# A change to a kernel

A Trainium2 kernel in Tile for eight cores. Each change is traced through the code before it is run; then its result is given, and at the end why.

## The inputs

From the reference program:

~~~python
kernel_name = 'mk_adj_preln_d4_adj_r2_753952'
~~~

The reference program's inputs, by name, type and shape, before any split over the cores:

~~~text
x: bfloat16 [1354, 256]
adj: bfloat16 [1354, 1354]
L0_gnn_Wq: bfloat16 [256, 256]
L0_gnn_bq: bfloat16 [256]
L0_gnn_Wk: bfloat16 [256, 256]
L0_gnn_bk: bfloat16 [256]
L0_gnn_Wv: bfloat16 [256, 256]
L0_gnn_bv: bfloat16 [256]
L1_gnn_W_sa: bfloat16 [256, 256]
L1_gnn_a_sa: bfloat16 [1, 512]
L1_gnn_W_gcnb: bfloat16 [256, 256]
L1_gnn_b_gcnb: bfloat16 [256]
L1_gnn_Wa: bfloat16 [1, 512]
L1_gnn_ba: bfloat16 [1]
L1_gnn_Wb: bfloat16 [1, 512]
L1_gnn_bb: bfloat16 [1]
L2_gnn_W: bfloat16 [256, 256]
L2_gnn_b: bfloat16 [256]
L3_gnn_W: bfloat16 [256, 256]
L3_gnn_U: bfloat16 [256, 256]
~~~

## The kernel

This version passes the check below.

~~~python
import numpy as np
import ml_dtypes
import concourse.bass as bass
from concourse import mybir
BF = mybir.dt.bfloat16
F32 = mybir.dt.float32
AF = mybir.ActivationFunctionType
OP = mybir.AluOpType
AX = mybir.AxisListType
N, D, NC = 1354, 256, 8
Q = 170
NT = (96, 74)
WT = (96, 80)
NCH = (6, 5)
C0 = (0, 6)
C = 11
BIG = 1.0e30
BANKS = ((0, 3), (3, 3), (6, 3), (9, 2))
ALL = [list(range(NC))]
def input_shard_spec():
    return {}
def _slot_tables():
    pad = np.zeros((1, 5, 128), np.float32)
    p = np.arange(128)
    r, a = p // 16, p % 16
    for c in range(5):
        l = 96 + 5 * a + c
        pad[0, c, (l >= Q) | (r * Q + l >= N)] = -BIG
    diag = np.full((128, C, Q), 1000.0, np.float32)
    for i in range(Q):
        a_i, c_i = (i // 6, i % 6) if i < 96 else ((i - 96) // 5, 6 + (i - 96) % 5)
        diag[:, c_i, i] = p - a_i
    pid16 = np.repeat(16.0 * np.arange(8, dtype=np.float32), 128)[:, None]
    bf = ml_dtypes.bfloat16
    return pad.astype(bf), diag.astype(bf), pid16.astype(np.float32)
def kernel(tc, ins, outs):
    with tc.manual_schedule():
        _body(tc, ins, outs)
def _body(tc, ins, outs):
    nc = tc.nc
    out = outs[0]
    pe, dve, act, pool, sp = nc.tensor, nc.vector, nc.scalar, nc.gpsimd, nc.sync
    pad_np, diag_np, pid_np = _slot_tables()
    pad_d = nc.inline_tensor(pad_np, name="padtab")
    diag_d = nc.inline_tensor(diag_np, name="diagtab")
    pid_d = nc.inline_tensor(pid_np, name="pidtab")
    pid = sp.partition_id()
    why = "partition_id is 0..7"
    def within(v, lo, hi):
        return nc.s_assert_within(v, lo, hi, skip_runtime_bounds_check_because=why)
    row0 = sp.snap(pid * Q)
    row1 = sp.snap(pid * Q + 96)
    row2 = within(sp.snap(pid * Q + 164 - (pid // 7) * 6), 164, 1348)
    with tc.sbuf_pool(name="sb", bufs=1) as sb, tc.psum_pool(name="ps", bufs=1) as ps:
        def S(shape, dt, name):
            return sb.tile(shape, dt, name=name)
        def bank(name, dt=F32):
            return ps.tile([128, 512 if dt == F32 else 1024], dt, name=name, tag="st", bufs=4)
        def acc(name):
            return ps.tile([128, 512], F32, name=name, tag="acc", bufs=2)
        def small(name, dt=F32):
            return ps.tile([128, 512 if dt == F32 else 1024], dt, name=name, tag="sm", bufs=2)
        xt = S([96, 2, D], BF, "xt")
        sp.dma_start(out=xt[0:96, 0, :], in_=ins["x"][bass.ds(row0, 96), :])
        sp.dma_start(out=xt[0:68, 1, :], in_=ins["x"][bass.ds(row1, 68), :])
        sp.dma_start(out=xt[68:74, 1, :], in_=ins["x"][bass.ds(row2, 6), :])
        W = {}
        def wtile(nm):
            W[nm] = S([128, 2, D], BF, nm + "_s")
        def loadw(nm, eng):
            if nm not in W:
                wtile(nm)
            eng.dma_start(out=W[nm][:], in_=ins[nm][:, :].rearrange("(k p) f -> p k f", p=128))
        def loadr(nm, n, eng):
            W[nm] = S([1, n], BF, nm + "_s")
            src = ins[nm]
            src = src[:].unsqueeze(0) if len(src.shape) == 1 else src[:, :]
            eng.dma_start(out=W[nm][:], in_=src)
        loadw("L0_gnn_Wq", act)
        loadw("L0_gnn_Wk", act)
        warm_src = S([128, 512], BF, "warm_src")
        dve.memset(warm_src[:], 0.0)
        warm_act = S([1, 2], F32, "warm_act")
        act.activation(warm_act[:, 0:1], warm_src[0:1, 0:1], AF.Exp)
        def warm(n, cols=512):
            w = acc("warm")
            for _ in range(n):
                pe.matmul(w[:, 0:cols], warm_src[:, 0:128], warm_src[:, 0:cols], start=True, stop=True)
        loadw("L0_gnn_Wv", act)
        loadr("L0_gnn_bq", D, act)
        loadr("L0_gnn_bv", D, act)
        padr = S([1, 5, 128], BF, "padr")
        act.dma_start(out=padr[:], in_=pad_d[:, :, :])
        ident = S([128, 128], BF, "ident")
        onesb = S([128, 176], BF, "onesb")
        mhalf = S([128, 2], F32, "mhalf")
        pool.memset(onesb[:], 1.0)
        pool.affine_select(ident[:], onesb[:, 0:128], pattern=[[-1, 128]], compare_op=OP.is_equal,
                           fill=0.0, base=0, channel_multiplier=1)
        pool.memset(mhalf[:], -0.5)
        adjn = S([96, 2, NC * Q], BF, "adjn")
        pool.memset(adjn[:, :, N:NC * Q], 0.0)
        adj = ins["adj"]
        sp.dma_start(out=adjn[0:96, 0, 0:N], in_=adj[bass.ds(row0, 96), :])
        sp.dma_start(out=adjn[0:68, 1, 0:N], in_=adj[bass.ds(row1, 68), :])
        sp.dma_start(out=adjn[68:74, 1, 0:N], in_=adj[bass.ds(row2, 6), :])
        loadw("L1_gnn_W_sa", sp)
        loadr("L1_gnn_a_sa", 512, sp)
        loadr("L1_gnn_Wa", 512, sp)
        loadr("L1_gnn_Wb", 512, sp)
        loadr("L1_gnn_ba", 1, sp)
        loadr("L1_gnn_bb", 1, sp)
        pid16 = S([128, 1], F32, "pid16")
        sp.dma_start(out=pid16[:], in_=pid_d[bass.ds(sp.snap(pid * 128), 128), :])
        hn = [S([96, 2, D], BF, f"hn{i}") for i in range(6)]
        yn = S([96, 2, D], BF, "yn")
        ht = {i: S([128, 2, 176], BF, f"ht{i}") for i in (0, 1, 3)}
        gv0 = [S([128, NCH[t], 258], BF, f"gva{t}") for t in range(2)]
        gh1 = [S([128, NCH[t], D], BF, f"ghb{t}") for t in range(2)]
        gh2 = [S([128, NCH[t], D], BF, f"ghc{t}") for t in range(2)]
        gv3 = [S([128, NCH[t], D], BF, f"gvd{t}") for t in range(2)]
        gt0 = [S([128, 2, NC, WT[t]], BF, f"gta{t}") for t in range(2)]
        gt3 = [S([128, 2, NC, WT[t]], BF, f"gtd{t}") for t in range(2)]
        go = [S([NT[t], NC, D], BF, f"go{t}") for t in range(2)]
        gs = [S([66, NC, WT[t]], BF, f"gs{t}") for t in range(2)]
        srow = S([65, 2, 176], BF, "srow")
        mrow = S([66, Q], BF, "mrow")
        wlr = S([128, 2, 2, 65], BF, "wlr")
        adjb = [S([96, 2, NC, WT[t]], BF, f"adjb{t}") for t in range(2)]
        pool.memset(ht[0][:, :, Q:176], 0.0)
        for t in range(2):
            pool.memset(gv0[t][:, :, 256:257], 1.0)
        pool.memset(adjb[1][:, 0, :, 74:80], 0.0)
        pool.memset(adjb[1][:, 1, :, 74:80], 0.0)
        warm(6)
        shared = [g[:, :, 0:D] for g in gv0] + [g[:] for g in gh1 + gh2 + gv3 + gt0 + gt3 + go] + [g[64:66] for g in gs]
        with tc.collective(replica_groups=ALL, sems=16, shared_outs=shared) as cc:
            sem = list(cc.sems)
            nsem = [0]
            def send(dst, src, pattern, acquire, **sizes):
                s = sem[nsem[0]]
                nsem[0] += 1
                kw = {"sizes": sizes} if sizes else {}
                inc = cc.remote_dma_broadcast_einops(dst, src, remote_sem=s, repeat=pattern, **kw)
                return (s, inc, acquire)
            def arrive(*tokens):
                for s, inc, acquire in tokens:
                    cc.wait_inc(s, inc, acquire=acquire)
            def send_rows(g, h, t):
                w = WT[t]
                return send(g[t][:, :, 0:D], h[0:w, t, :], "R (a c) f -> S (R a) c f", [g[t][:, :, 0:D]],
                            a=16, c=NCH[t])
            def send_t(g, h, t):
                return send(g[t][:], h[:, :, t * 96:t * 96 + WT[t]], "R p k f -> S p k R f", [g[t][:]])
            def key_t(g, k, c):
                t = 0 if c < 6 else 1
                return g[t][:, k].rearrange("p r f -> p (r f)")[:, c - C0[t]::NCH[t]]
            def key_n(g, c):
                t = 0 if c < 6 else 1
                return g[t][:, c - C0[t]]
            def layernorm(i, src, pre, post):
                st, mv, ve, rs, xc = [], [], [], [], []
                for t in range(2):
                    st.append(S([96, 6], F32, f"st{i}{t}"))
                    mv.append(S([96, 2], F32, f"mv{i}{t}"))
                    ve.append(S([96, 1], F32, f"ve{i}{t}"))
                    rs.append(S([96, 1], F32, f"rs{i}{t}"))
                    xc.append(S([96, D], F32, f"xc{i}{t}"))
                def stats(t):
                    dve.bn_stats(st[t][0:NT[t]], src[0:NT[t], t, :])
                def rstd(t):
                    n = NT[t]
                    dve.bn_aggr(mv[t][0:n], st[t][0:n])
                    dve.tensor_scalar(ve[t][0:n], mv[t][0:n, 1:2], 1e-5, None, OP.add)
                    pool.tensor_tensor(rs[t][0:n], ve[t][0:n], mhalf[0:n, 0:1], OP.pow)
                def center(t):
                    n = NT[t]
                    dve.tensor_scalar(xc[t][0:n], src[0:n, t, :], mv[t][0:n, 0:1], 0.0, OP.subtract, OP.max)
                pre(0)
                stats(0)
                rstd(0)
                pre(1)
                center(0)
                stats(1)
                act.mul(hn[i][0:96, 0, :], xc[0][:], rs[0][:])
                post(0)
                rstd(1)
                center(1)
                dve.tensor_scalar(hn[i][0:74, 1, :], xc[1][0:74], rs[1][0:74], None, OP.mult)
                post(1)
            def transpose_own(i, t, eng):
                n = NT[t]
                pt = small(f"pt{i}{t}", BF)
                v = pt[:, 0:192].rearrange("p (k f) -> p k f", k=2)
                for k in range(2):
                    pe.transpose(v[:, k, 0:n], hn[i][0:n, t, k * 128:k * 128 + 128], ident[0:n, 0:n])
                dst = ht[i][:, :, t * 96:t * 96 + n]
                if eng is act:
                    act.copy(dst, v[:, :, 0:n])
                else:
                    dve.tensor_copy(dst, v[:, :, 0:n])
            def col_of(row_ap, n, p, off):
                for j in range(n):
                    pe.matmul(p[:, off + j:off + j + 1], row_ap[:, j * 128:(j + 1) * 128], onesb[0:1, 0:1],
                              start=True, stop=True, skip_group_check=True)
            def transpose_w(w, dst, tag):
                p = small(tag, BF)
                v = p[:, 0:512].rearrange("p (k f) -> p k f", k=2)
                for dk in range(2):
                    for ek in range(2):
                        pe.transpose(v[:, dk, ek * 128:ek * 128 + 128], w[:, ek, dk * 128:dk * 128 + 128], ident[:])
                act.copy(dst[:], v)
            def matw(lw, rw, dst, scale, tag):
                p = acc(tag)
                v = p[:].rearrange("p (k f) -> p k f", k=2)
                for dk in range(2):
                    for ek in range(2):
                        pe.matmul(v[:, dk, :], lw[:, ek, dk * 128:dk * 128 + 128], rw[:, ek, :],
                                  start=(dk == 0 and ek == 0), stop=(dk == 1 and ek == 1), skip_group_check=True)
                act.mul(dst[:], v, scale)
            def queries(m, hT, tag, bias=None):
                p = acc(tag)
                v = p[:, 0:2 * Q].rearrange("p (k f) -> p k f", k=2)
                for mk in range(2):
                    for k in range(2):
                        pe.matmul(v[:, mk, :], m[:, k, mk * 128:mk * 128 + 128], hT[:, k, 0:Q],
                                  start=(mk == 0 and k == 0), stop=(mk == 1 and k == 1), skip_group_check=True)
                g = S([128, 2, Q], BF, tag + "s")
                if bias is not None:
                    for mk in range(2):
                        dve.tensor_scalar(g[:, mk, :], v[:, mk, :], bias[:, mk:mk + 1], None, OP.add)
                else:
                    dve.tensor_copy(g[:], v)
                return g
            def own_rows(hT, w, dst, t, tag, eng, bias=None):
                n = NT[t]
                p = small(tag)
                if bias is not None:
                    pe.matmul(p[0:n, 0:D], onesb[0:1, 0:n], bias[:, :], start=True, stop=False, skip_group_check=True)
                for k in range(2):
                    pe.matmul(p[0:n, 0:D], hT[:, k, t * 96:t * 96 + n], w[:, k, :],
                              start=(k == 0 and bias is None), stop=(k == 1), skip_group_check=True)
                if eng is act:
                    act.copy(dst[0:n, t, :], p[0:n, 0:D])
                else:
                    dve.tensor_copy(dst[0:n, t, :], p[0:n, 0:D])
            Wq, Wk = W["L0_gnn_Wq"], W["L0_gnn_Wk"]
            m0 = S([128, 2, D], BF, "m0")
            matw(Wq, Wk, m0, 1.0 / 16.0, "m0p")
            wvT = S([128, 2, D], BF, "wvT")
            bqc = S([128, 2], BF, "bqc")
            c0 = S([128, 2], F32, "c0")
            e_t0, e_h1, e_h2, e_t3 = [], [], [], []
            def post0(t):
                if t == 0:
                    transpose_w(W["L0_gnn_Wv"], wvT, "wvp")
                transpose_own(0, t, act if t == 0 else dve)
                e_t0.append(send_t(gt0, ht[0], t))
                if t == 0:
                    bqp = small("bqp")
                    col_of(W["L0_gnn_bq"], 2, bqp, 0)
                    act.copy(bqc[:], bqp[:, 0:2])
                    c0p = small("c0p")
                    for m in range(2):
                        for k in range(2):
                            pe.matmul(c0p[:, m:m + 1], Wk[:, k, m * 128:m * 128 + 128], bqc[:, k:k + 1],
                                      start=(m == 0 and k == 0), stop=(m == 1 and k == 1), skip_group_check=True)
                    act.mul(c0[:], c0p[:, 0:2], 1.0 / 16.0)
            layernorm(0, xt, lambda t: None, post0)
            pool.memset(hn[4][64:96, 1, :], 0.0)
            own_rows(ht[0], wvT, hn[4], 0, "v0p", act, W["L0_gnn_bv"])
            e_v0 = send_rows(gv0, hn[4], 0)
            own_rows(ht[0], wvT, hn[4], 1, "v1p", act, W["L0_gnn_bv"])
            e_v1 = send_rows(gv0, hn[4], 1)
            late = ("L1_gnn_W_gcnb", "L2_gnn_W", "L3_gnn_W", "L3_gnn_U")
            for nm in late:
                wtile(nm)
                pool.memset(W[nm][:, 0, 0:1], 0.0)
            adjc = S([128, 11, 176], BF, "adjc")
            pool.memset(adjc[:, :, 0:6], 0.0)
            pool.memset(adjc[:, :, 170:176], 1.0)
            pool.memset(adjc[:, 10, :], 0.0)
            diagt = S([128, C, Q], BF, "diagt")
            pool.memset(diagt[:, 0, 0:1], 0.0)
            loadw("L1_gnn_W_gcnb", sp)
            loadr("L1_gnn_b_gcnb", D, sp)
            loadr("L2_gnn_b", D, sp)
            sp.dma_start(out=diagt[:], in_=diag_d[:, :, :])
            o7 = sp.snap((pid // 7) * 6)
            dst0 = within(sp.snap(6 - o7), 0, 6)
            colv = adj[:, bass.ds(within(sp.snap(row0 - o7), 0, 1184), Q)]
            sp.dma_start(out=adjc[:, 0:10, bass.ds(dst0, Q)],
                         in_=colv[0:1280, :].rearrange("(c p) i -> p c i", p=128))
            sp.dma_start(out=adjc[0:74, 10, bass.ds(dst0, Q)], in_=colv[1280:1354, :])
            for nm in late[1:]:
                loadw(nm, sp)
            for i in range(1, 4):
                pool.memset(hn[i][64:96, 1, :], 0.0)
            pool.memset(hn[5][64:96, 1, :], 0.0)
            pool.memset(yn[64:96, 1, :], 0.0)
            pool.memset(ht[3][:, :, Q:176], 0.0)
            for t in range(2):
                pool.memset(gs[t][0:64], 0.0)
                pool.memset(gs[t][0:1], 1.0)
                pool.memset(gs[t][32:33], 1.0)
            pool.memset(srow[64:65], 0.0)
            pool.memset(mrow[:], 0.0)
            pool.memset(mrow[64:66, :], 1.0)
            pool.memset(wlr[:], 0.0)
            for t in range(2):
                n = NT[t]
                v = adjn[0:n, t, :].rearrange("p (r f) -> p r f", r=NC)
                dve.tensor_copy(adjb[0][0:n, t], v[:, :, 0:96])
                dve.tensor_copy(adjb[1][0:n, t, :, 0:74], v[:, :, 96:Q])
            g0 = queries(m0, ht[0], "g0", c0)
            adjt = S([128, C, Q], BF, "adjt")
            for grp, (c_, nch) in enumerate(BANKS):
                pt = bank(f"adjp{grp}", BF)
                for j in range(nch):
                    kt = 0 if c_ + j < 6 else 1
                    for t in range(2):
                        n = NT[t]
                        src = adjb[kt][0:n, t].rearrange("p r f -> p (r f)")[:, c_ + j - C0[kt]::NCH[kt]]
                        pe.transpose(pt[:, j * Q + t * 96:j * Q + t * 96 + n], src, ident[0:n, 0:n])
                d = adjt[:, c_:c_ + nch, :]
                s = pt[:, 0:nch * Q].rearrange("p (c f) -> p c f", f=Q)
                if grp % 2 == 0:
                    act.copy(d, s)
                else:
                    dve.tensor_copy(d, s)
            ident2 = S([128, 128], BF, "ident2")
            dve.tensor_scalar(ident2[:], ident[:], 2.0, None, OP.mult)
            def prefill(tag, lhs, rhs, pads):
                banks = []
                for b, (c_, nch) in enumerate(BANKS):
                    st = bank(f"{tag}{b}")
                    banks.append(st)
                    pe.matmul(st[:, 0:nch * Q], lhs[:], rhs[:, c_:c_ + nch, :],
                              start=True, stop=False, skip_group_check=True)
                    if pads and b >= 2:
                        for j in range(nch):
                            pe.matmul(st[:, j * Q:(j + 1) * Q], padr[:, c_ + j - 6, :], onesb[0:1, 0:Q],
                                      start=False, stop=False, skip_group_check=True)
                return banks
            def scores(i, banks, g, gt):
                pm = S([128, 4, Q], BF, f"pm{i}")
                pmc = S([128, Q], BF, f"pmc{i}")
                for b, (c_, nch) in enumerate(BANKS):
                    st = banks[b]
                    for j in range(nch):
                        for k in range(2):
                            pe.matmul(st[:, j * Q:(j + 1) * Q], key_t(gt, k, c_ + j), g[:, k, :],
                                      start=False, stop=(j == nch - 1 and k == 1), skip_group_check=True)
                    dve.tensor_reduce(pm[:, b, :], st[:, 0:nch * Q].rearrange("p (c f) -> p f c", f=Q), AX.X, OP.max)
                    if b == 1:
                        dve.tensor_tensor(pmc[:], pm[:, 0, :], pm[:, 1, :], OP.max)
                    if b >= 2:
                        dve.tensor_tensor(pmc[:], pmc[:], pm[:, b, :], OP.max)
                return pmc
            def neg_max(i, pmc):
                pt = small(f"pmt{i}", BF)
                v = pt[0:96, 0:256].rearrange("p (t f) -> p t f", t=2)
                nm = S([96, 2], BF, f"nm{i}")
                for t in range(2):
                    n = NT[t]
                    pe.transpose(v[0:n, t, :], pmc[:, t * 96:t * 96 + n], ident[:])
                for t in range(2):
                    n = NT[t]
                    dve.tensor_reduce(nm[0:n, t:t + 1], v[0:n, t, :], AX.X, OP.max, negate=True)
                return nm
            def exps(i, banks, nm):
                et = S([128, C, Q], BF, f"et{i}")
                for b, (c_, nch) in enumerate(BANKS):
                    w = banks[b][:, 0:nch * Q].rearrange("p (c f) -> p c f", f=Q)
                    for t in range(2):
                        n = NT[t]
                        pe.matmul(w[:, :, t * 96:t * 96 + n], nm[0:n, t:t + 1].to_broadcast([n, 128]),
                                  ident[0:n, 0:n].unsqueeze(1).to_broadcast([n, nch, n]),
                                  start=False, stop=(t == 1), skip_group_check=True)
                    act.activation(et[:, c_:c_ + nch, :], w, AF.Exp)
                return et
            def rowsum_into(p, et, chunks):
                for c in chunks:
                    for t in range(2):
                        n = NT[t]
                        pe.matmul(p[0:n, t:t + 1], et[:, c, t * 96:t * 96 + n], onesb[:, 0:1],
                                  start=(c == 0 and t == 0), stop=(c == C - 1), skip_group_check=True)
            def values(tag, g, wts, width, between=None):
                o = [acc(f"{tag}{t}") for t in range(2)]
                for b, (c_, nch) in enumerate(BANKS):
                    for c in range(c_, c_ + nch):
                        for t in range(2):
                            n = NT[t]
                            pe.matmul(o[t][0:n, 0:width], wts[:, c, t * 96:t * 96 + n], key_n(g, c)[:, 0:width],
                                      start=(c == 0), stop=(c == C - 1), skip_group_check=True)
                    if between is not None:
                        between(b, c_, nch)
                return o
            def gather_t(g, et, p, chunks):
                for c in chunks:
                    for k in range(2):
                        pe.matmul(p[k][:, 0:Q], key_n(g, c)[:, k * 128:k * 128 + 128], et[:, c, :],
                                  start=(c == 0), stop=(c == C - 1), skip_group_check=True)
            def evac(p, name):
                u = S([128, 2, Q], BF, name)
                act.copy(u[:, 0, :], p[0][:, 0:Q])
                dve.tensor_copy(u[:, 1, :], p[1][:, 0:Q])
                return u
            def project(u, w, tag, t, bias=None):
                p = bank(tag)
                n = NT[t]
                if bias is not None:
                    pe.matmul(p[0:n, 0:D], onesb[0:1, 0:n], bias[:, :], start=True, stop=False, skip_group_check=True)
                for k in range(2):
                    pe.matmul(p[0:n, 0:D], u[:, k, t * 96:t * 96 + n], w[:, k, :],
                              start=(bias is None and k == 0), stop=(k == 1), skip_group_check=True)
                return p
            sb0 = prefill("s0b", ident2, adjt, True)
            arrive(*e_t0)
            pmc0 = scores(0, sb0, g0, gt0)
            wsT = S([128, 2, D], BF, "wsT")
            transpose_w(W["L1_gnn_W_sa"], wsT, "wsp")
            cols_p = small("colsp")
            col_of(W["L1_gnn_a_sa"], 4, cols_p, 0)
            col_of(W["L1_gnn_Wa"], 4, cols_p, 4)
            col_of(W["L1_gnn_Wb"], 4, cols_p, 8)
            wcol = S([128, 3, 4], BF, "wcol")
            act.copy(wcol[:], cols_p[:, 0:12].rearrange("p (w j) -> p w j", w=3))
            warm(3)
            nm0 = neg_max(0, pmc0)
            et0 = exps(0, sb0, nm0)
            wlr_p = small("wlrp")
            for lr in range(2):
                for m in range(2):
                    for k in range(2):
                        pe.matmul(wlr_p[:, lr * 2 + m:lr * 2 + m + 1], wsT[:, k, m * 128:m * 128 + 128],
                                  wcol[:, 0, lr * 2 + k:lr * 2 + k + 1], start=(k == 0), stop=(k == 1), skip_group_check=True)
            whl = S([128, 2, 4], BF, "whl")
            dve.tensor_copy(whl[:, 0, :], wlr_p[:, 0:4])
            dve.tensor_tensor(whl[:, 1, :], wlr_p[:, 0:4], whl[:, 0, :], OP.subtract)
            dve.tensor_copy(wlr[:, :, :, 0], whl[:, :, 0:2])
            dve.tensor_copy(wlr[:, :, :, 32], whl[:, :, 0:2])
            dve.tensor_copy(wlr[:, :, :, 64], whl[:, :, 2:4])
            gb_r = S([1, 2], BF, "gb_r")
            dve.tensor_copy(gb_r[:, 0:1], W["L1_gnn_ba"][:])
            dve.tensor_copy(gb_r[:, 1:2], W["L1_gnn_bb"][:])
            wg = S([128, 4, 2], BF, "wg")
            dve.tensor_copy(wg[:], wcol[:, 1:3, :].rearrange("p w j -> p j w"))
            m1 = S([128, C, Q], BF, "m1")
            dve.tensor_scalar(m1[:], adjt[:], 0.0, BIG, OP.is_equal, OP.mult)
            at = S([128, C, Q], BF, "at")
            dve.tensor_scalar(at[:], adjt[:], 0.0, None, OP.not_equal)
            ac = S([128, 11, 176], BF, "ac")
            dve.tensor_scalar(ac[:], adjc[:], 0.0, None, OP.not_equal)
            arrive(e_v0, e_v1)
            o0 = values("o0", gv0, et0, 257)
            rd0 = S([96, 2], F32, "rd0")
            x1 = S([96, 2, D], F32, "x1")
            for t in range(2):
                dve.reciprocal(rd0[0:NT[t], t:t + 1], o0[t][0:NT[t], 256:257])
            def pre1(t):
                n = NT[t]
                dve.scalar_tensor_tensor(x1[0:n, t, :], o0[t][0:n, 0:D], rd0[0:n, t:t + 1], xt[0:n, t, :], OP.mult, OP.add)
            def post1(t):
                e_h1.append(send_rows(gh1, hn[1], t))
                transpose_own(1, t, act)
            rsum = small("rsum")
            rowsum_into(rsum, at, range(C))
            w3T = S([128, 2, D], BF, "w3T")
            transpose_w(W["L3_gnn_W"], w3T, "w3p")
            t1T = S([128, 2, D], BF, "t1T")
            matw(W["L3_gnn_U"], w3T, t1T, 1.0, "t1p")
            m3 = S([128, 2, D], BF, "m3")
            matw(t1T, w3T, m3, 1.0, "m3p")
            rsum_s = S([96, 2], F32, "rsum_s")
            for t in range(2):
                act.copy(rsum_s[0:NT[t], t:t + 1], rsum[0:NT[t], t:t + 1])
            warm(4)
            layernorm(1, x1, pre1, post1)
            slr_p = small("slrp")
            for hl in range(2):
                for k in range(2):
                    pe.matmul(slr_p[0:65, 0:Q], wlr[:, hl, k, :], ht[1][:, k, 0:Q],
                              start=(hl == 0 and k == 0), stop=(hl == 1 and k == 1))
            dve.tensor_copy(srow[64:65, 0, 0:Q], slr_p[64:65, 0:Q])
            dve.tensor_tensor(srow[64:65, 1, 0:Q], slr_p[64:65, 0:Q], srow[64:65, 0, 0:Q], OP.subtract)
            e_s = [send(gs[t][64:66], srow[64:65, :, t * 96:t * 96 + WT[t]], "R p h f -> S (p h) R f", [gs[t][64:66]])
                   for t in range(2)]
            dve.tensor_copy(mrow[0:33, :], slr_p[0:33, 0:Q])
            dve.tensor_tensor(mrow[32:33, :], slr_p[32:33, 0:Q], mrow[32:33, :], OP.subtract)
            vb = prefill("vb", ident, m1, False)
            x1h = S([96, 2, D], F32, "x1h")
            for t in range(2):
                n = NT[t]
                pool.tensor_scalar(x1h[0:n, t, :], x1[0:n, t, :], 0.5, None, OP.add)
            s3 = S([128, C, Q], BF, "s3")
            dve.scalar_tensor_tensor(s3[:], diagt[:], pid16[:, 0:1], adjt[:], OP.is_equal, OP.add)
            warm(4)
            tt_p = [acc("ttp0"), acc("ttp1")]
            arrive(e_h1[0])
            gather_t(gh1, adjt, tt_p, range(0, 6))
            arrive(e_s[0], e_s[1])
            ea = S([128, C, Q], F32, "ea")
            eb = S([128, C, Q], F32, "eb")
            et1 = S([128, C, Q], BF, "et1")
            vv = []
            for b, (c_, nch) in enumerate(BANKS):
                st = vb[b]
                for j in range(nch):
                    kt = 0 if c_ + j < 6 else 1
                    gsv = gs[kt][:].rearrange("k r f -> k (r f)")
                    pe.matmul(st[:, j * Q:(j + 1) * Q], gsv[:, c_ + j - C0[kt]::NCH[kt]], mrow[:],
                              start=False, stop=(j == nch - 1), skip_group_check=True)
                vv.append(st[:, 0:nch * Q].rearrange("p (c f) -> p c f", f=Q))
            def span(x, b):
                c_, nch = BANKS[b]
                return x[:, c_:c_ + nch, :]
            def lmul(b, eng):
                if eng is act:
                    act.mul(span(ea, b), vv[b], 0.01)
                else:
                    dve.tensor_scalar(span(ea, b), vv[b], 0.01, None, OP.mult)
            def lmax(b):
                dve.tensor_tensor(span(eb, b), vv[b], span(ea, b), OP.max)
            def lexp(b):
                act.activation(span(et1, b), span(eb, b), AF.Exp, scale=-1.0)
            lmul(0, act)
            lmul(2, dve)
            lmul(1, act)
            lmul(3, act)
            lmax(0)
            lexp(0)
            lmax(1)
            lexp(1)
            lmax(2)
            arrive(e_h1[1])
            gather_t(gh1, adjt, tt_p, range(6, C))
            tt = S([128, 2, Q], BF, "tts")
            act.copy(tt[:, 0, :], tt_p[0][:, 0:Q])
            act.copy(tt[:, 1, :], tt_p[1][:, 0:Q])
            lexp(2)
            lmax(3)
            lexp(3)
            u_p = [acc("u1p0"), acc("u1p1")]
            den1 = small("den1")
            gather_t(gh1, et1, u_p, range(0, 3))
            rowsum_into(den1, et1, range(0, 3))
            gate_p = small("gatep")
            for t in range(2):
                n = NT[t]
                o = gate_p[0:n, t * 2:t * 2 + 2]
                pe.matmul(o, onesb[0:1, 0:n], gb_r[:], start=(t == 0), stop=False, skip_group_check=True)
                for k in range(2):
                    pe.matmul(o, ht[1][:, k, t * 96:t * 96 + n], wg[:, 2 + k, :], start=False, stop=False, skip_group_check=True)
                for k in range(2):
                    pe.matmul(o, tt[:, k, t * 96:t * 96 + n], wg[:, k, :], start=False, stop=(k == 1), skip_group_check=True)
            gth = S([96, 4], F32, "gth")
            for t in range(2):
                n = NT[t]
                act.activation(gth[0:n, 2 * t:2 * t + 2], gate_p[0:n, 2 * t:2 * t + 2], AF.Tanh, scale=0.5)
                dve.tensor_scalar(gth[0:n, 2 * t:2 * t + 2], gth[0:n, 2 * t:2 * t + 2], 0.5, 0.5, OP.mult, OP.add)
            gather_t(gh1, et1, u_p, range(3, 6))
            rowsum_into(den1, et1, range(3, 6))
            yb = S([96, 2, D], F32, "yb")
            pb = bank("pb")
            first = True
            for t in range(2):
                n = NT[t]
                pe.matmul(pb[0:n, t * D:t * D + D], onesb[0:1, 0:n], W["L1_gnn_b_gcnb"][:, :], start=first, stop=False, skip_group_check=True)
                first = False
                for k in range(2):
                    pe.matmul(pb[0:n, t * D:t * D + D], tt[:, k, t * 96:t * 96 + n], W["L1_gnn_W_gcnb"][:, k, :],
                              start=False, stop=(k == 1), skip_group_check=True)
            for t in range(2):
                n = NT[t]
                dve.tensor_scalar(yb[0:n, t, :], pb[0:n, t * D:t * D + D], gth[0:n, 2 * t + 1:2 * t + 2], None, OP.mult)
            gather_t(gh1, et1, u_p, range(6, 9))
            rowsum_into(den1, et1, range(6, 9))
            rowsum_into(den1, et1, range(9, C))
            gather_t(gh1, et1, u_p, range(9, C))
            u1 = evac(u_p, "u1s")
            ca = S([96, 2], F32, "ca")
            for t in range(2):
                n = NT[t]
                dve.tensor_scalar(ca[0:n, t:t + 1], den1[0:n, t:t + 1], 1e-5, None, OP.add)
            for t in range(2):
                n = NT[t]
                dve.reciprocal(ca[0:n, t:t + 1], ca[0:n, t:t + 1])
            for t in range(2):
                n = NT[t]
                dve.tensor_tensor(ca[0:n, t:t + 1], ca[0:n, t:t + 1], gth[0:n, 2 * t:2 * t + 1], OP.mult)
            y1 = S([96, 2, D], F32, "y1")
            th = S([96, 2, D], F32, "th")
            x2 = S([96, 2, D], F32, "x2")
            pa = [project(u1, W["L1_gnn_W_sa"], f"pa{t}", t) for t in range(2)]
            for t in range(2):
                n = NT[t]
                dve.scalar_tensor_tensor(y1[0:n, t, :], pa[t][0:n, 0:D], ca[0:n, t:t + 1], yb[0:n, t, :], OP.mult, OP.add)
                act.activation(th[0:n, t, :], y1[0:n, t, :], AF.Tanh, scale=0.5)
            def pre2(t):
                n = NT[t]
                dve.scalar_tensor_tensor(x2[0:n, t, :], th[0:n, t, :], 0.5, x1h[0:n, t, :], OP.mult, OP.add)
            def post2(t):
                e_h2.append(send_rows(gh2, hn[2], t))
            warm(3)
            deg_p = small("degp")
            for c in range(11):
                for t in range(2):
                    n = NT[t]
                    pe.matmul(deg_p[0:n, t:t + 1], ac[:, c, 6 + t * 96:6 + t * 96 + n], onesb[:, 0:1],
                              start=(c == 0 and t == 0), stop=(c == 10), skip_group_check=True)
            b2p = small("b2p")
            pe.matmul(b2p[0:96, 0:D], onesb[0:1, 0:96], W["L2_gnn_b"][:, :], start=True, stop=True)
            warm(8)
            layernorm(2, x2, pre2, post2)
            rdeg = S([96, 2], F32, "rdeg")
            rb = S([96, 2], F32, "rb")
            for t in range(2):
                dve.reciprocal(rdeg[0:NT[t], t:t + 1], deg_p[0:NT[t], t:t + 1])
            for t in range(2):
                n = NT[t]
                dve.tensor_tensor(rb[0:n, t:t + 1], rsum_s[0:n, t:t + 1], rdeg[0:n, t:t + 1], OP.mult)
            x2b = S([96, 2, D], F32, "x2b")
            for t in range(2):
                n = NT[t]
                dve.scalar_tensor_tensor(x2b[0:n, t, :], b2p[0:n, 0:D], rb[0:n, t:t + 1], x2[0:n, t, :], OP.mult, OP.add)
            nb3 = S([128, C, Q], BF, "nb3")
            dve.tensor_scalar(nb3[:], s3[:], 0.0, -BIG, OP.is_le, OP.mult)
            warm(8)
            u2_p = [acc("u2p0"), acc("u2p1")]
            arrive(e_h2[0])
            gather_t(gh2, at, u2_p, range(0, 6))
            arrive(e_h2[1])
            gather_t(gh2, at, u2_p, range(6, C))
            u2 = evac(u2_p, "u2s")
            o2 = [project(u2, W["L2_gnn_W"], f"o2{t}", t) for t in range(2)]
            x3 = S([96, 2, D], F32, "x3")
            def pre3(t):
                n = NT[t]
                dve.scalar_tensor_tensor(x3[0:n, t, :], o2[t][0:n, 0:D], rdeg[0:n, t:t + 1], x2b[0:n, t, :], OP.mult, OP.add)
            def post3(t):
                transpose_own(3, t, act if t == 0 else dve)
                e_t3.append(send_t(gt3, ht[3], t))
            warm(9)
            layernorm(3, x3, pre3, post3)
            W3 = W["L3_gnn_W"]
            g3 = queries(m3, ht[3], "g3")
            own_rows(ht[3], W3, hn[5], 0, "v30p", act)
            e_v30 = send_rows(gv3, hn[5], 0)
            own_rows(ht[3], W3, hn[5], 1, "v31p", act)
            e_v31 = send_rows(gv3, hn[5], 1)
            sb3 = prefill("s3b", ident, nb3, False)
            warm(3)
            arrive(*e_t3)
            pmc3 = scores(3, sb3, g3, gt3)
            warm(5)
            nm3 = neg_max(3, pmc3)
            et3 = exps(3, sb3, nm3)
            es3 = S([128, C, Q], BF, "es3")
            for b in range(4):
                dve.tensor_tensor(span(es3, b), span(et3, b), span(s3, b), OP.mult)
            den3 = small("den3")
            arrive(e_v30, e_v31)
            o3 = [acc(f"o3{t}") for t in range(2)]
            for b, (c_, nch) in enumerate(BANKS):
                rowsum_into(den3, et3, range(c_, c_ + nch))
                for c in range(c_, c_ + nch):
                    for t in range(2):
                        n = NT[t]
                        pe.matmul(o3[t][0:n, 0:D], es3[:, c, t * 96:t * 96 + n], key_n(gv3, c)[:, 0:D],
                                  start=(c == 0), stop=(c == C - 1), skip_group_check=True)
            rd3 = S([96, 2], F32, "rd3")
            for t in range(2):
                n = NT[t]
                dve.reciprocal(rd3[0:n, t:t + 1], den3[0:n, t:t + 1])
            e_y = []
            for t in range(2):
                n = NT[t]
                dve.scalar_tensor_tensor(yn[0:n, t, :], o3[t][0:n, 0:D], rd3[0:n, t:t + 1], x3[0:n, t, :], OP.mult, OP.add)
                e_y.append(send(go[t][:], yn[0:n, t, :], "R p f -> S p R f", [go[t][:]]))
            lo, hi = 0, 96
            for t in range(2):
                arrive(e_y[t])
                sp.dma_start(out=out[0:1190, :].rearrange("(r l) f -> l r f", l=Q)[lo:hi], in_=go[t][:, 0:7, :])
                last = 96 if t == 0 else 68
                act.dma_start(out=out[1190 + lo:1190 + lo + last, :], in_=go[t][0:last, 7, :])
                lo, hi = 96, Q
~~~

## The check

Each version is built for the chip and then run in the instruction-level simulator with its race detector on. The run must end, and the outputs must be finite and agree with the reference within bounds. A version can fail by a data race, a semaphore race, a deadlock, NaN or inf, wrong values, a read of memory that it has not written, or a refusal by the build. The simulator fills memory that was never written with NaN and refuses most reads of bytes that still belong to an earlier tile. Tile gives a tile its slot at its first write; tiles of one tag take their slots in the order in which the code first writes them, while other ready work may be reordered; a deadlock over slots is found when the kernel is built.

## Change 1, to the kernel above

~~~diff
--- before.py
+++ after.py
@@ -20,12 +20,12 @@
 def input_shard_spec():
     return {}
 def _slot_tables():
-    pad = np.zeros((1, 5, 128), np.float32)
+    pad = np.zeros((128, 5), np.float32)
     p = np.arange(128)
     r, a = p // 16, p % 16
     for c in range(5):
         l = 96 + 5 * a + c
-        pad[0, c, (l >= Q) | (r * Q + l >= N)] = -BIG
+        pad[(l >= Q) | (r * Q + l >= N), c] = -BIG
     diag = np.full((128, C, Q), 1000.0, np.float32)
     for i in range(Q):
         a_i, c_i = (i // 6, i % 6) if i < 96 else ((i - 96) // 5, 6 + (i - 96) % 5)
@@ -87,10 +87,6 @@
             for _ in range(n):
                 pe.matmul(w[:, 0:cols], warm_src[:, 0:128], warm_src[:, 0:cols], start=True, stop=True)
         loadw("L0_gnn_Wv", act)
-        loadr("L0_gnn_bq", D, act)
-        loadr("L0_gnn_bv", D, act)
-        padr = S([1, 5, 128], BF, "padr")
-        act.dma_start(out=padr[:], in_=pad_d[:, :, :])
         ident = S([128, 128], BF, "ident")
         onesb = S([128, 176], BF, "onesb")
         mhalf = S([128, 2], F32, "mhalf")
@@ -98,12 +94,18 @@
         pool.affine_select(ident[:], onesb[:, 0:128], pattern=[[-1, 128]], compare_op=OP.is_equal,
                            fill=0.0, base=0, channel_multiplier=1)
         pool.memset(mhalf[:], -0.5)
+        ident2 = S([128, 128], BF, "ident2")
+        dve.tensor_scalar(ident2[:], ident[:], 2.0, None, OP.mult)
         adjn = S([96, 2, NC * Q], BF, "adjn")
         pool.memset(adjn[:, :, N:NC * Q], 0.0)
         adj = ins["adj"]
         sp.dma_start(out=adjn[0:96, 0, 0:N], in_=adj[bass.ds(row0, 96), :])
         sp.dma_start(out=adjn[0:68, 1, 0:N], in_=adj[bass.ds(row1, 68), :])
         sp.dma_start(out=adjn[68:74, 1, 0:N], in_=adj[bass.ds(row2, 6), :])
+        loadr("L0_gnn_bq", D, sp)
+        loadr("L0_gnn_bv", D, sp)
+        padc = S([128, 5], BF, "padc")
+        sp.dma_start(out=padc[:], in_=pad_d[:, :])
         loadw("L1_gnn_W_sa", sp)
         loadr("L1_gnn_a_sa", 512, sp)
         loadr("L1_gnn_Wa", 512, sp)
@@ -130,6 +132,7 @@
         pool.memset(ht[0][:, :, Q:176], 0.0)
         for t in range(2):
             pool.memset(gv0[t][:, :, 256:257], 1.0)
+        pool.memset(hn[4][64:96, 1, :], 0.0)
         pool.memset(adjb[1][:, 0, :, 74:80], 0.0)
         pool.memset(adjb[1][:, 1, :, 74:80], 0.0)
         warm(6)
@@ -158,7 +161,7 @@
             def key_n(g, c):
                 t = 0 if c < 6 else 1
                 return g[t][:, c - C0[t]]
-            def layernorm(i, src, pre, post):
+            def layernorm(i, src, pre, post, mid=None):
                 st, mv, ve, rs, xc = [], [], [], [], []
                 for t in range(2):
                     st.append(S([96, 6], F32, f"st{i}{t}"))
@@ -183,11 +186,17 @@
                 center(0)
                 stats(1)
                 act.mul(hn[i][0:96, 0, :], xc[0][:], rs[0][:])
-                post(0)
+                send0 = post(0)
                 rstd(1)
+                if send0:
+                    send0()
                 center(1)
+                if mid:
+                    mid()
                 dve.tensor_scalar(hn[i][0:74, 1, :], xc[1][0:74], rs[1][0:74], None, OP.mult)
-                post(1)
+                send1 = post(1)
+                if send1:
+                    send1()
             def transpose_own(i, t, eng):
                 n = NT[t]
                 pt = small(f"pt{i}{t}", BF)
@@ -251,24 +260,30 @@
             bqc = S([128, 2], BF, "bqc")
             c0 = S([128, 2], F32, "c0")
             e_t0, e_h1, e_h2, e_t3 = [], [], [], []
+            adjt = S([128, C, Q], BF, "adjt")
+            def adj_blocks(t):
+                n = NT[t]
+                v = adjn[0:n, t, :].rearrange("p (r f) -> p r f", r=NC)
+                dve.tensor_copy(adjb[0][0:n, t], v[:, :, 0:96])
+                dve.tensor_copy(adjb[1][0:n, t, :, 0:74], v[:, :, 96:Q])
             def post0(t):
+                transpose_own(0, t, act)
                 if t == 0:
-                    transpose_w(W["L0_gnn_Wv"], wvT, "wvp")
-                transpose_own(0, t, act if t == 0 else dve)
-                e_t0.append(send_t(gt0, ht[0], t))
-                if t == 0:
-                    bqp = small("bqp")
-                    col_of(W["L0_gnn_bq"], 2, bqp, 0)
-                    act.copy(bqc[:], bqp[:, 0:2])
-                    c0p = small("c0p")
-                    for m in range(2):
-                        for k in range(2):
-                            pe.matmul(c0p[:, m:m + 1], Wk[:, k, m * 128:m * 128 + 128], bqc[:, k:k + 1],
-                                      start=(m == 0 and k == 0), stop=(m == 1 and k == 1), skip_group_check=True)
-                    act.mul(c0[:], c0p[:, 0:2], 1.0 / 16.0)
-            layernorm(0, xt, lambda t: None, post0)
-            pool.memset(hn[4][64:96, 1, :], 0.0)
-            own_rows(ht[0], wvT, hn[4], 0, "v0p", act, W["L0_gnn_bv"])
+                    own_rows(ht[0], wvT, hn[4], 0, "v0p", act, W["L0_gnn_bv"])
+                return lambda: e_t0.append(send_t(gt0, ht[0], t))
+            bqp = small("bqp")
+            col_of(W["L0_gnn_bq"], 2, bqp, 0)
+            transpose_w(W["L0_gnn_Wv"], wvT, "wvp")
+            act.copy(bqc[:], bqp[:, 0:2])
+            c0p = small("c0p")
+            for m in range(2):
+                for k in range(2):
+                    pe.matmul(c0p[:, m:m + 1], Wk[:, k, m * 128:m * 128 + 128], bqc[:, k:k + 1],
+                              start=(m == 0 and k == 0), stop=(m == 1 and k == 1), skip_group_check=True)
+            act.mul(c0[:], c0p[:, 0:2], 1.0 / 16.0)
+            warm(2)
+            layernorm(0, xt, lambda t: None, post0, lambda: adj_blocks(0))
+            adj_blocks(1)
             e_v0 = send_rows(gv0, hn[4], 0)
             own_rows(ht[0], wvT, hn[4], 1, "v1p", act, W["L0_gnn_bv"])
             e_v1 = send_rows(gv0, hn[4], 1)
@@ -307,13 +322,7 @@
             pool.memset(mrow[:], 0.0)
             pool.memset(mrow[64:66, :], 1.0)
             pool.memset(wlr[:], 0.0)
-            for t in range(2):
-                n = NT[t]
-                v = adjn[0:n, t, :].rearrange("p (r f) -> p r f", r=NC)
-                dve.tensor_copy(adjb[0][0:n, t], v[:, :, 0:96])
-                dve.tensor_copy(adjb[1][0:n, t, :, 0:74], v[:, :, 96:Q])
             g0 = queries(m0, ht[0], "g0", c0)
-            adjt = S([128, C, Q], BF, "adjt")
             for grp, (c_, nch) in enumerate(BANKS):
                 pt = bank(f"adjp{grp}", BF)
                 for j in range(nch):
@@ -328,19 +337,17 @@
                     act.copy(d, s)
                 else:
                     dve.tensor_copy(d, s)
-            ident2 = S([128, 128], BF, "ident2")
-            dve.tensor_scalar(ident2[:], ident[:], 2.0, None, OP.mult)
             def prefill(tag, lhs, rhs, pads):
                 banks = []
                 for b, (c_, nch) in enumerate(BANKS):
                     st = bank(f"{tag}{b}")
                     banks.append(st)
+                    padded = pads and b >= 2
+                    if padded:
+                        pe.matmul(st[:, 0:nch * Q], ident[:], padc[:, c_ - 6:c_ - 6 + nch].unsqueeze(2).to_broadcast([128, nch, Q]),
+                                  start=True, stop=False, skip_group_check=True)
                     pe.matmul(st[:, 0:nch * Q], lhs[:], rhs[:, c_:c_ + nch, :],
-                              start=True, stop=False, skip_group_check=True)
-                    if pads and b >= 2:
-                        for j in range(nch):
-                            pe.matmul(st[:, j * Q:(j + 1) * Q], padr[:, c_ + j - 6, :], onesb[0:1, 0:Q],
-                                      start=False, stop=False, skip_group_check=True)
+                              start=not padded, stop=False, skip_group_check=True)
                 return banks
             def scores(i, banks, g, gt):
                 pm = S([128, 4, Q], BF, f"pm{i}")
@@ -426,7 +433,7 @@
             col_of(W["L1_gnn_Wb"], 4, cols_p, 8)
             wcol = S([128, 3, 4], BF, "wcol")
             act.copy(wcol[:], cols_p[:, 0:12].rearrange("p (w j) -> p w j", w=3))
-            warm(3)
+            warm(4)
             nm0 = neg_max(0, pmc0)
             et0 = exps(0, sb0, nm0)
             wlr_p = small("wlrp")
@@ -466,16 +473,10 @@
                 transpose_own(1, t, act)
             rsum = small("rsum")
             rowsum_into(rsum, at, range(C))
-            w3T = S([128, 2, D], BF, "w3T")
-            transpose_w(W["L3_gnn_W"], w3T, "w3p")
-            t1T = S([128, 2, D], BF, "t1T")
-            matw(W["L3_gnn_U"], w3T, t1T, 1.0, "t1p")
-            m3 = S([128, 2, D], BF, "m3")
-            matw(t1T, w3T, m3, 1.0, "m3p")
             rsum_s = S([96, 2], F32, "rsum_s")
             for t in range(2):
                 act.copy(rsum_s[0:NT[t], t:t + 1], rsum[0:NT[t], t:t + 1])
-            warm(4)
+            warm(7)
             layernorm(1, x1, pre1, post1)
             slr_p = small("slrp")
             for hl in range(2):
@@ -495,10 +496,14 @@
                 pool.tensor_scalar(x1h[0:n, t, :], x1[0:n, t, :], 0.5, None, OP.add)
             s3 = S([128, C, Q], BF, "s3")
             dve.scalar_tensor_tensor(s3[:], diagt[:], pid16[:, 0:1], adjt[:], OP.is_equal, OP.add)
-            warm(4)
             tt_p = [acc("ttp0"), acc("ttp1")]
             arrive(e_h1[0])
             gather_t(gh1, adjt, tt_p, range(0, 6))
+            arrive(e_h1[1])
+            gather_t(gh1, adjt, tt_p, range(6, C))
+            tt = S([128, 2, Q], BF, "tts")
+            act.copy(tt[:, 0, :], tt_p[0][:, 0:Q])
+            act.copy(tt[:, 1, :], tt_p[1][:, 0:Q])
             arrive(e_s[0], e_s[1])
             ea = S([128, C, Q], F32, "ea")
             eb = S([128, C, Q], F32, "eb")
@@ -524,6 +529,26 @@
                 dve.tensor_tensor(span(eb, b), vv[b], span(ea, b), OP.max)
             def lexp(b):
                 act.activation(span(et1, b), span(eb, b), AF.Exp, scale=-1.0)
+            gate_p = small("gatep")
+            for t in range(2):
+                n = NT[t]
+                o = gate_p[0:n, t * 2:t * 2 + 2]
+                pe.matmul(o, onesb[0:1, 0:n], gb_r[:], start=(t == 0), stop=False, skip_group_check=True)
+                for k in range(2):
+                    pe.matmul(o, ht[1][:, k, t * 96:t * 96 + n], wg[:, 2 + k, :], start=False, stop=False, skip_group_check=True)
+                for k in range(2):
+                    pe.matmul(o, tt[:, k, t * 96:t * 96 + n], wg[:, k, :], start=False, stop=(k == 1), skip_group_check=True)
+            yb = S([96, 2, D], F32, "yb")
+            pb = small("pb")
+            first = True
+            for t in range(2):
+                n = NT[t]
+                pe.matmul(pb[0:n, t * D:t * D + D], onesb[0:1, 0:n], W["L1_gnn_b_gcnb"][:, :], start=first, stop=False, skip_group_check=True)
+                first = False
+                for k in range(2):
+                    pe.matmul(pb[0:n, t * D:t * D + D], tt[:, k, t * 96:t * 96 + n], W["L1_gnn_W_gcnb"][:, k, :],
+                              start=False, stop=(k == 1), skip_group_check=True)
+            warm(4)
             lmul(0, act)
             lmul(2, dve)
             lmul(1, act)
@@ -533,47 +558,23 @@
             lmax(1)
             lexp(1)
             lmax(2)
-            arrive(e_h1[1])
-            gather_t(gh1, adjt, tt_p, range(6, C))
-            tt = S([128, 2, Q], BF, "tts")
-            act.copy(tt[:, 0, :], tt_p[0][:, 0:Q])
-            act.copy(tt[:, 1, :], tt_p[1][:, 0:Q])
             lexp(2)
             lmax(3)
             lexp(3)
+            gth = S([96, 4], F32, "gth")
+            for t in range(2):
+                n = NT[t]
+                act.activation(gth[0:n, 2 * t:2 * t + 2], gate_p[0:n, 2 * t:2 * t + 2], AF.Tanh, scale=0.5)
+                dve.tensor_scalar(gth[0:n, 2 * t:2 * t + 2], gth[0:n, 2 * t:2 * t + 2], 0.5, 0.5, OP.mult, OP.add)
+            for t in range(2):
+                n = NT[t]
+                dve.tensor_scalar(yb[0:n, t, :], pb[0:n, t * D:t * D + D], gth[0:n, 2 * t + 1:2 * t + 2], None, OP.mult)
             u_p = [acc("u1p0"), acc("u1p1")]
-            den1 = small("den1")
+            den1 = bank("den1")
             gather_t(gh1, et1, u_p, range(0, 3))
             rowsum_into(den1, et1, range(0, 3))
-            gate_p = small("gatep")
-            for t in range(2):
-                n = NT[t]
-                o = gate_p[0:n, t * 2:t * 2 + 2]
-                pe.matmul(o, onesb[0:1, 0:n], gb_r[:], start=(t == 0), stop=False, skip_group_check=True)
-                for k in range(2):
-                    pe.matmul(o, ht[1][:, k, t * 96:t * 96 + n], wg[:, 2 + k, :], start=False, stop=False, skip_group_check=True)
-                for k in range(2):
-                    pe.matmul(o, tt[:, k, t * 96:t * 96 + n], wg[:, k, :], start=False, stop=(k == 1), skip_group_check=True)
-            gth = S([96, 4], F32, "gth")
-            for t in range(2):
-                n = NT[t]
-                act.activation(gth[0:n, 2 * t:2 * t + 2], gate_p[0:n, 2 * t:2 * t + 2], AF.Tanh, scale=0.5)
-                dve.tensor_scalar(gth[0:n, 2 * t:2 * t + 2], gth[0:n, 2 * t:2 * t + 2], 0.5, 0.5, OP.mult, OP.add)
             gather_t(gh1, et1, u_p, range(3, 6))
             rowsum_into(den1, et1, range(3, 6))
-            yb = S([96, 2, D], F32, "yb")
-            pb = bank("pb")
-            first = True
-            for t in range(2):
-                n = NT[t]
-                pe.matmul(pb[0:n, t * D:t * D + D], onesb[0:1, 0:n], W["L1_gnn_b_gcnb"][:, :], start=first, stop=False, skip_group_check=True)
-                first = False
-                for k in range(2):
-                    pe.matmul(pb[0:n, t * D:t * D + D], tt[:, k, t * 96:t * 96 + n], W["L1_gnn_W_gcnb"][:, k, :],
-                              start=False, stop=(k == 1), skip_group_check=True)
-            for t in range(2):
-                n = NT[t]
-                dve.tensor_scalar(yb[0:n, t, :], pb[0:n, t * D:t * D + D], gth[0:n, 2 * t + 1:2 * t + 2], None, OP.mult)
             gather_t(gh1, et1, u_p, range(6, 9))
             rowsum_into(den1, et1, range(6, 9))
             rowsum_into(den1, et1, range(9, C))
@@ -602,16 +603,17 @@
                 dve.scalar_tensor_tensor(x2[0:n, t, :], th[0:n, t, :], 0.5, x1h[0:n, t, :], OP.mult, OP.add)
             def post2(t):
                 e_h2.append(send_rows(gh2, hn[2], t))
-            warm(3)
-            deg_p = small("degp")
+            deg_p = bank("degp")
             for c in range(11):
                 for t in range(2):
                     n = NT[t]
                     pe.matmul(deg_p[0:n, t:t + 1], ac[:, c, 6 + t * 96:6 + t * 96 + n], onesb[:, 0:1],
                               start=(c == 0 and t == 0), stop=(c == 10), skip_group_check=True)
-            b2p = small("b2p")
+            b2p = bank("b2p")
             pe.matmul(b2p[0:96, 0:D], onesb[0:1, 0:96], W["L2_gnn_b"][:, :], start=True, stop=True)
-            warm(8)
+            w3T = S([128, 2, D], BF, "w3T")
+            transpose_w(W["L3_gnn_W"], w3T, "w3p")
+            warm(3)
             layernorm(2, x2, pre2, post2)
             rdeg = S([96, 2], F32, "rdeg")
             rb = S([96, 2], F32, "rb")
@@ -626,7 +628,11 @@
                 dve.scalar_tensor_tensor(x2b[0:n, t, :], b2p[0:n, 0:D], rb[0:n, t:t + 1], x2[0:n, t, :], OP.mult, OP.add)
             nb3 = S([128, C, Q], BF, "nb3")
             dve.tensor_scalar(nb3[:], s3[:], 0.0, -BIG, OP.is_le, OP.mult)
-            warm(8)
+            t1T = S([128, 2, D], BF, "t1T")
+            matw(W["L3_gnn_U"], w3T, t1T, 1.0, "t1p")
+            m3 = S([128, 2, D], BF, "m3")
+            matw(t1T, w3T, m3, 1.0, "m3p")
+            warm(3)
             u2_p = [acc("u2p0"), acc("u2p1")]
             arrive(e_h2[0])
             gather_t(gh2, at, u2_p, range(0, 6))
@@ -639,9 +645,9 @@
                 n = NT[t]
                 dve.scalar_tensor_tensor(x3[0:n, t, :], o2[t][0:n, 0:D], rdeg[0:n, t:t + 1], x2b[0:n, t, :], OP.mult, OP.add)
             def post3(t):
-                transpose_own(3, t, act if t == 0 else dve)
-                e_t3.append(send_t(gt3, ht[3], t))
-            warm(9)
+                transpose_own(3, t, act)
+                return lambda: e_t3.append(send_t(gt3, ht[3], t))
+            warm(8)
             layernorm(3, x3, pre3, post3)
             W3 = W["L3_gnn_W"]
             g3 = queries(m3, ht[3], "g3")
@@ -650,7 +656,6 @@
             own_rows(ht[3], W3, hn[5], 1, "v31p", act)
             e_v31 = send_rows(gv3, hn[5], 1)
             sb3 = prefill("s3b", ident, nb3, False)
-            warm(3)
             arrive(*e_t3)
             pmc3 = scores(3, sb3, g3, gt3)
             warm(5)
~~~

### Trace

1. Hunks in order.
- `_slot_tables`: `pad` becomes [128,5], partition by chunk.
- The loads of `L0_gnn_bq` and `L0_gnn_bv` move from act to sp; `padr` gives way to `padc` [128,5], loaded on sp.
- `ident2` moves up, on DVE after `affine_select`.
- The memset of `hn[4][64:96, 1, :]` moves up.
- `layernorm` gains `mid` and calls what `post` returns, `send0` and `send1`.
- `adjt` is declared early; `adj_blocks` replaces the later copy loop; `post0` is rewritten; the bq, Wv and c0 work (tag "sm": bqp, wvp, c0p) goes before layernorm 0; `warm(2)` (tag "acc") is added.
- `prefill` puts a pad matmul first in banks 2 and 3.
- `w3T`, `t1T`, `m3` move from before layernorm 1 to around layernorm 2; warm counts change.
- `arrive(e_h1[1])`, its gather and `tt` go ahead of `arrive(e_s…)`.
- `gatep` and `pb` go ahead of the leaky/exp work; `pb` goes from "st" to "sm"; `den1`, `degp`, `b2p` go from "sm" to "st".
- `post3` evacuates on act and returns a lambda.

2. Pad table. `pad[(l >= Q) | (r * Q + l >= N), c] = -BIG` uses a 128-entry mask and an integer column, so row p of column c holds the value that `pad[0, c, p]` held. The inline tensor is [128,5] and `act.dma_start(out=padr…)` becomes `sp.dma_start(out=padc[:], in_=pad_d[:, :])`, with matching shapes. No printed line still uses `padr`.

3. Pad matmul. For b=2, c_=6 and nch=3: `padc[:, 0:3]` broadcast to [128,3,170] gives 510 columns. For b=3, c_=9: `padc[:, 3:5]`, 340 columns. Identity stationary yields padc[p,c] in each column; zero times -1e30 remains finite. This has `start=True` over exactly the columns that the adjacency matmul then adds to with `start=not padded`, that is False. Is the clear repeated anywhere? No: banks 0 and 1 take True on the adjacency matmul, and each bank has one first clear. The Trainium skill's PSUM page says a later matmul without that flag adds where the bit is set, which the full-width first matmul did. Both operands are bf16 in SBUF, at most 512 columns. `sb3` passes pads=False and is unchanged. A pad score is still about -1e30, whose exponential is 0.

4. Does `ident2` on DVE block something? It reads `ident`, written by pool after `memset(onesb)`; pool waits for no DVE work there. It closes at once: the prefill that reads `ident2` comes far later.

5. Early "sm" slots (two). bqp takes slot A, wvp B, c0p needs one of them. A is freed by `act.copy(bqc[:], bqp[:, 0:2])`, which on act stands after the copy of wvp. That copy needs only PE transposes issued before c0p. Then pt00 takes bqp's slot (freed), v0p takes c0p's (freed by `act.mul(c0…)`), pt01 takes pt00's, v1p v0p's. Each evacuation precedes in code the reuse. No cycle.

6. Sources for `post0`. `own_rows(ht[0], wvT, hn[4], 0 …)` reads `wvT`, written by `transpose_w` before layernorm 0, `ht[0]` columns 0:96, written one line earlier, and `L0_gnn_bv`, loaded on sp. `c0` is written before `queries(m0, ht[0], "g0", c0)`. `hn[4]` rows 74:80 of t=1, sent by `send_rows` with w=80, come from the memset of 64:96, which now precedes the copy into 0:74; program order gives the copy the last word.

7. Lambdas and semaphores. `send0 = post(0)` runs `send_t` once; t is post's parameter, not a loop variable, so each closure keeps its own value. `post1` and `post2` return None and still send inside. Sends: 2 t0, 2 v0, 2 h1, 2 s, 2 h2, 2 t3, 2 v3, 2 y, in total 16, against `sems=16`. Each token has its own semaphore, so reordered waits cannot be met by another increment. `e_t0` is filled t=0 then 1 before `arrive(*e_t0)`.

8. Could deferring a send let its source be overwritten? `ht[0][…0:96]` is followed only by a write to 96:170. `ht[0][…170:176]` was memset. For `ht[3]` the memset of 170:176 stands ahead as before. Nothing rewrites the sources.

9. `adj_blocks(0)` runs on DVE between `center(0…1)` and the t=1 scaling. It reads `adjn[0:96,0,:]`: 1354 columns from DMA, 6 from the pool memset, 1360 = 8×170. It fills `adjb[0][0:96,0]` and `adjb[1][…0:74]`; columns 74:80 were memset. `adj_blocks(1)` comes before the transposes. DVE may stall on the sp DMA, which depends on no DVE compute. Closed.

10. Layernorm 1 and "acc" (two slots). o00 and o01 hold both. `warm(7)` is issued before `pre1(0)`, which still reads o00: is that a cycle? PE waits for the release of o00; `pre1(0)` on DVE needs rd0, o0 and xt only, all from earlier work; DVE ahead of it waits on no later matmul. Act's `rsum_s` copies need rsum, issued on PE before the warm. So it drains. Then ttp0 takes o01's slot after `pre1(1)`, ttp1 takes the warm's. Next warm(4) takes ttp0's, freed by `act.copy(tt[:, 0, :]…)` above it; u1p0 takes ttp1's, u1p1 the warm's.

11. Middle "sm" order: wlrp, rsum, pt10, pt11, slrp, gatep, pb, w3p, pt30. pt11 reuses rsum, freed by the `rsum_s` copies. gatep reuses pt11; pb reuses slrp, freed by the `srow` and `mrow` writes, which are above. w3p reuses gatep, freed by the Tanh; pt30 reuses pb, freed by the `yb` writes. All above their reuse.

12. "st" order (four): vb0..3, den1, pa0, pa1, degp, b2p, o20, o21, s3b0..3. den1 takes vb0, freed after `lmul(0)` and `lmax(0)`; pa0 takes vb1, pa1 vb2, degp vb3 (freed by `lmax(3)`). b2p takes den1, freed by the first `ca` writes. o20 and o21 take pa0 and pa1, freed by `y1`. s3b0 takes degp, freed by `rdeg`; s3b1 takes b2p, freed by `x2b`. All those readers stand above the reuse. The first writes come in this order, so no slot cycle exists.

13. Gate and pb values. gate reads `tt`, copied by act before; `gb_r` and `wg` were set earlier. The t=1 group uses start False in other columns of a bank whose quadrants the t=0 clear (0:96) covered, so it overwrites first, then adds. `gth` is written before `yb` reads it, and `ca` and `y1` come later.

14. `w3T` is written before layernorm 2, `t1T` after, then `m3`, which `g3 = queries(m3…)` reads after layernorm 3. t1p takes u1p1's slot, freed by `evac`; m3p the warm's; warm(3) t1p's, freed by the act copy; u2p0 and u2p1 follow. PE waits on act for t1T; act has no wait on PE work after m3p. Closed.

15. Arrivals: `arrive(e_h1[1])` now precedes `arrive(e_s…)`; both sends were issued on every core in or after layernorm 1, before either wait, so no core waits for a send behind that wait. The gsv matmuls still follow `arrive(e_s[0], e_s[1])`.

16. Weighing: no fault was found. The riskiest new access is the broadcast pad matmul that now opens banks 2 and 3; `start=not padded` together with its full width closes it. The next is the early warm on o00's slot, closed by `pre1(0)` needing only earlier work. The remaining doubt is the builder's handling of the zero-step last dimension, which no printed line contradicts. A pass is forecast.

Verdict before the run: it passes the check (chance of passing: 88 in 100).

### Result

The version passed the check.

## Why change 1 passed

A near version deadlocked:

~~~text
concourse.bass_interp.DeadlockException: Deadlock detected!
Tile w3p_776 (needed by I-777, InstMatmult from kernel.py::220) is waiting for a slot of tag 'sm' of pool 'ps' (bufs=2); all of that tag's slots are held by b2p_773, degp_750.
If the tiles on a line above must be live at the same time, raise bufs= for their tag or give some of them another tag.
Core 0, ins I-778, InstMatmult from kernel.py::220 deadlocked waiting for instruction I-777, InstMatmult from kernel.py::220 to start in instruction I-778
Core 0, ins I-779, InstMatmult from kernel.py::220 deadlocked waiting for instruction I-778, InstMatmult from kernel.py::220 to start in instruction I-779
[cut]
~~~

From that version to this one:

~~~diff
--- before.py
+++ after.py
@@ -604,5 +604,5 @@
             def post2(t):
                 e_h2.append(send_rows(gh2, hn[2], t))
-            deg_p = small("degp")
+            deg_p = bank("degp")
             for c in range(11):
                 for t in range(2):
@@ -610,5 +610,5 @@
                     pe.matmul(deg_p[0:n, t:t + 1], ac[:, c, 6 + t * 96:6 + t * 96 + n], onesb[:, 0:1],
                               start=(c == 0 and t == 0), stop=(c == 10), skip_group_check=True)
-            b2p = small("b2p")
+            b2p = bank("b2p")
             pe.matmul(b2p[0:96, 0:D], onesb[0:1, 0:96], W["L2_gnn_b"][:, :], start=True, stop=True)
             w3T = S([128, 2, D], BF, "w3T")
~~~

The tightest place is `transpose_w(W["L3_gnn_W"], w3T, "w3p")`, issued before `layernorm(2, x2, pre2, post2)`. `degp` and `b2p` are written just before it, but their readers, `dve.reciprocal(rdeg…)` and the `x2b` line, stand after that layernorm.

The rule comes from the message: `w3p_776` waits for a slot of tag 'sm' (bufs=2) held by `b2p_773, degp_750`. In the near version both were `small`, so they filled the tag. PE then stalls at `w3p`, and `act.copy(dst[:], v)` stalls behind it. Likely the cycle closes so: `act.mul(hn[2]…)` is queued behind that copy, the t=0 send needs its output, and the `pow` of `rstd(1)` is queued behind the send, holding DVE short of `rdeg`. The send's engine is not printed, and the printed part of the message names only the slot, its holders and the matmuls that wait.

Here `deg_p = bank("degp")` and `b2p = bank("b2p")` use tag "st" (bufs=4). `degp` takes `vb3`'s slot, freed by `lmax(3)`; `b2p` takes `den1`'s, freed by the `ca` line. `w3p` takes `gatep`'s "sm" slot, freed by the Tanh. Their next "st" reuses, `s3b0` and `s3b1`, come after `rdeg` and `x2b`.

Before the change `w3p` was issued ahead of layernorm 1, and the next "sm" tile after `b2p` was `pt30`, after those readers.

On a chip. No chip run of this version is shown, and a pass in the simulator leaves that open.

The trace in hindsight. The forecast was right. Steps 11 and 12 decided it. Step 11 has "w3p reuses gatep, freed by the Tanh", and step 12 puts `degp` in `vb3`'s slot and `b2p` in `den1`'s, with readers above each reuse; both orders recount. The 16 sends of step 7 also recount against `sems=16`. No step's conclusion proves false here, but step 7 is wrong in one detail: `send0 = post(0)` only returns the lambda, and the later `send0()` runs `send_t`. The trace did not say what moving those two tiles prevented. Step 16's doubt over the builder's handling of the zero-step broadcast of `padc` is settled by the pass for this build and simulator. Step 15 treats each `arrive` as a wait, which is inexact: by default `cc.wait_inc` only declares the coming count and holds no engine, and this core's later accesses of the `acquire=` buffers wait for it. The step's conclusion stands, since the sends are still issued before those accesses.

To carry over. When a tile's first write is moved between another tile's write and its late reader, list the tag's tiles in first-write order and check that each reused slot's last reader does not depend on the waiting instruction, including through queued copies.
